# A change to a kernel

A Trainium2 kernel in Tile. Each change is traced through the code before it is run; then its result is given, and at the end why.

## The inputs

From the reference program:

~~~python
kernel_name = 'mk_adj_resnorm_d4_adj_128_c7d676'
~~~

The reference program's inputs, by name, type and shape:

~~~text
x: float32 [2708, 128]
adj: float32 [2708, 2708]
L0_gnn_W: float32 [128, 128]
L0_gnn_a: float32 [256, 1]
L1_gnn_W: float32 [128, 128]
L1_gnn_b: float32 [128]
L2_gnn_W: float32 [128, 128]
L2_gnn_a: float32 [64]
L3_gnn_msg_w: float32 [128, 256]
L3_gnn_msg_b: float32 [128]
L3_gnn_upd_w: float32 [128, 256]
L3_gnn_upd_b: float32 [128]
L3_gnn_ln_w: float32 [128]
L3_gnn_ln_b: float32 [128]
~~~

## The kernel

This version passes the check below. Parts that the changes do not touch are left out, as marked.

~~~python
from contextlib import ExitStack
import concourse.bass as bass
import concourse.tile as tile
from concourse import mybir
from concourse._compat import with_exitstack
from concourse.masks import make_identity
F32 = mybir.dt.float32
BF16 = mybir.dt.bfloat16
I32 = mybir.dt.int32
U32 = mybir.dt.uint32
AF = mybir.ActivationFunctionType
ALU = mybir.AluOpType
AX = mybir.AxisListType
PSUM = bass.MemoryType.PSUM
DRAM = bass.MemoryType.DRAM
P = 128
BANK = 512
LN_EPS = 1e-5
# ... lines 19 to 22 left out
HEADS = 4
SLOTS = 24
# ... lines 25 to 62 left out
):
    nc = tc.nc
    N, D = x.shape
    NB = -(-N // P)
    NF = N // P
    NP = NB * P
    NC = -(-N // BANK)
    HD = D // HEADS
    HSCALE = float(HD) ** -0.5
    RESIDENT = 4
    HALVES = (range(0, 3), range(3, NC))
    def rows(b):
        return min(P, N - b * P)
    def blk(b):
        return slice(b * P, (b + 1) * P)
    const = ctx.enter_context(tc.tile_pool(name="s_const", bufs=1))
    small = ctx.enter_context(tc.tile_pool(name="s_small", bufs=3))
    dram = ctx.enter_context(tc.tile_pool(name="s_dram", bufs=1, space=DRAM))
    W_ = 2 * D + 2 * HEADS + 2
    XD = const.tile([P, NB, W_], F32, name="XD")
    X = XD[:, :, :D]
    XP = XD[:, :, D : W_ - 2]
    H = XP[:, :, :D]
    DD = XD[:, :, W_ - 2 :]
    nc.gpsimd.memset(X[:, NF:, :], 0.0)
    for k in (slice(0, NF // 2), slice(NF // 2, NF)):
# ... lines 89 to 91 left out
    nc.sync.dma_start(X[: rows(NF), NF, :], x[NF * P :, :])
    TAB = const.tile([P, sum(w for _, w in TABLE)], F32, name="TAB")
    nc.scalar.dma_start(TAB, consts)
    part, at = {}, 0
# ... lines 96 to 98 left out
    ident = part["ident"]
    def load_row(q, t, src):
        q.dma_start(t, src.partition_broadcast(P))
    W0 = const.tile([P, D], F32, name="W0")
    nc.scalar.dma_start(W0, w0)
    A1 = const.tile([P, D], F32, name="A1")
    load_row(nc.scalar, A1, a0[:D, :].rearrange("d o -> (d o)"))
    DG = const.tile([P, NB], F32, name="DG")
    nc.scalar.dma_start(DG, diag)
# ... lines 108 to 114 stand in the diff
    nc.gpsimd.memset(AJI, 0.0)
    for h in range(HEADS):
        k = slice(h * HD, (h + 1) * HD)
        nc.gpsimd.dma_start(AJI[k, h : h + 1], a2[:HD, :])
        nc.gpsimd.dma_start(AJI[k, HEADS + h : HEADS + h + 1], a2[HD:, :])
    WD = const.tile([P, D], F32, name="WD")
    nc.gpsimd.dma_start(WD, msgT[D:, :])
    W3 = const.tile([P, 3 * D], F32, name="W3")
    nc.gpsimd.dma_start(W3[:, :D], msgT[:D, :])
# ... lines 124 to 128 left out
    for i, src in enumerate((msg_b, msg_b, upd_b)):
        nc.gpsimd.dma_start(BIAS[:1, i * D : (i + 1) * D], src.partition_broadcast(1))
    LN_W = const.tile([P, D], F32, name="LN_W")
    load_row(nc.gpsimd, LN_W, ln_w)
    LN_B = const.tile([P, D], F32, name="LN_B")
    load_row(nc.gpsimd, LN_B, ln_b)
    LT = const.tile([P, P], F32, name="LT")
    nc.gpsimd.tensor_copy(LT, part["lt"])
    ONES = const.tile([P, P], F32, name="ONES")
    nc.vector.memset(ONES, 1.0)
    LANE = const.tile([P, P], BF16, name="LANE")
    nc.gpsimd.tensor_copy(LANE, part["lane"])
    SUM = const.tile([P, NB], F32, name="SUM")
    HALF = const.tile([P, NB], F32, name="HALF")
    nc.gpsimd.memset(HALF, -0.5)
    FL = const.tile([P, 8], F32, name="FL")
    nc.gpsimd.memset(FL, 0.0)
    V = const.tile([P, NB, SLOTS], F32, name="V")
    nc.gpsimd.memset(V, 0.0)
    LIDX = const.tile([P, NB, SLOTS], U32, name="LIDX")
# ... lines 149 to 156 stand in the diff
        t = small.tile(shape, F32, name=f"rs_t{tag}")
        keep(nc.vector.tensor_scalar(
            y.bitcast(I32), v.bitcast(I32), -0.5, float(0x5F3759DF), ALU.mult, ALU.add
        ))
        for step in range(3):
            keep(nc.vector.scalar_tensor_tensor(t, y, -0.5, y, ALU.mult, ALU.mult))
# ... lines 163 to 190 stand in the diff
        t = ps.tile([P, BANK], F32, name=name)
        for i, b in enumerate(blocks):
            nc.tensor.transpose(t[:, blk(i)], b, ident)
        xt = small.tile([P, BANK], F32, name="xt")
        nc.scalar.copy(xt[:, : len(blocks) * P], t[:, : len(blocks) * P])
        return xt
    HAVE = const.tile([P, NB], F32, name="HAVE")
    CNT = const.tile([P, NB], F32, name="CNT")
    stage = ExitStack()
    lists = stage.enter_context(tc.tile_pool(name="s_lists", bufs=1))
    held = stage.enter_context(tc.tile_pool(name="s_held", bufs=1))
    S = lists.tile([P, NP], F32, name="S")
    nc.gpsimd.memset(S[:, N:], 0.0)
    ACC = lists.tile([P, NB, 4], F32, name="ACC")
    UW = lists.tile([P, NB, 4], BF16, name="UW")
    nc.vector.memset(UW[:, :, 3:4], 1.0)
    F4 = lists.tile([P, NB, 4], BF16, name="F4")
    nc.vector.memset(F4[:, :, 3:4], 1.0)
    f = lists.tile([P, NB], F32, name="f")
    resident = {}
    def parts(dst, src, pool, n):
        rest = pool.tile([P, n], F32, name=f"rest{n}")
        nc.vector.tensor_copy(dst[:, :, 0], src)
        nc.vector.tensor_tensor(rest, src, dst[:, :, 0], ALU.subtract)
        nc.vector.tensor_copy(dst[:, :, 1], rest)
        nc.vector.tensor_tensor(rest, rest, dst[:, :, 1], ALU.subtract)
        nc.vector.tensor_copy(dst[:, :, 2], rest)
    with (
        tc.tile_pool(name="s1", bufs=1) as one,
        tc.tile_pool(name="s1h", bufs=4) as stream,
        tc.tile_pool(name="s1b", bufs=2) as sb,
        tc.tile_pool(name="s1_ps", bufs=2, space=PSUM) as ps,
        tc.tile_pool(name="s1_w", bufs=1, space=PSUM) as pw,
    ):
# ... lines 225 to 229 left out
        for bs in groups(4):
            n = len(bs)
            g = slice(bs[0], bs[-1] + 1)
            xt = transposed([X[:, b, :] for b in bs], ps)
# ... lines 234 to 237 left out
            for i, b in enumerate(bs):
                junk = sb.tile([P, D], F32, name="junk")
# ... lines 240 to 243 left out
            for jb in bs:
# ... lines 245 to 249 left out
                    sign = stream.tile([P, N], BF16, name="hi")
# ... lines 251 to 253 left out
                    a = stream.tile([P, N], BF16, name="hi")
# ... lines 255 to 257 left out
                for ib in range(NB):
                    nc.tensor.matmul(
                        ws[:, ib, :], m[:r, blk(ib)], UW[:r, jb, :],
                        start=jb == 0 and ib == 0, stop=jb == NB - 1,
                        skip_group_check=True,
                    )
        t = ps.tile([P, BANK], F32, name="tr_ps")
# ... lines 265 to 275 left out
        ends = one.tile([P, 2], F32, name="ends")
# ... lines 277 to 279 left out
        t = ps.tile([P, BANK], F32, name="tr_ps")
        nc.tensor.transpose(t[:2, :P], ends, ident)
        top = one.tile([2, 1], F32, name="top")
# ... lines 283 to 289 left out
        nc.scalar.activation(f, e, AF.Exp, bias=neg[:, 0:1])
# ... lines 291 to 296 left out
    def order(ps, nat):
        K = 32
        room = [nat.tile([P, N - 1], F32, name="nat") for _ in range(2)]
        at = [0, 0]
# ... lines 301 to 314 left out
        shape = [P, NB, K]
        oh = table_of(space(0, NB * K, BF16), K)
        compare(oh, shape, deg, part["kk"])
        before = table_of(space(0, (NB + 1) * K, BF16), K)
# ... lines 319 to 330 left out
        t = ps.tile([P, BANK], F32, name="q_ps")[:, :K]
# ... lines 332 to 335 left out
        place = table_of(space(0, NB * K, F32), K)
# ... lines 337 to 345 left out
        hi = space(0, NB, F32).bitcast(I32)
        nc.vector.tensor_scalar(hi, ri, 7, None, ALU.logical_shift_right)
        nc.vector.tensor_scalar(ri, ri, P - 1, None, ALU.bitwise_and)
        hif = space(0, NB, F32)
        nc.vector.tensor_copy(hif, hi)
# ... lines 351 to 355 left out
        shape = [P, NB, NB]
        on = table_of(space(1, NB * NB, BF16), NB)
        compare(on, shape, hif, part["kk"][:, :NB])
        B = space(1, 2 * NB * NB, BF16).rearrange("p (b a k) -> p b a k", a=2, k=NB)
        nc.vector.tensor_tensor(
            B[:, :, 0, :], on, part["kk"][:, :NB].unsqueeze(2).to_broadcast(shape), ALU.mult
        )
        nc.vector.tensor_scalar(B[:, :, 1, :], on, part["part"], None, ALU.mult)
        t = ps.tile([P, BANK], F32, name="q_ps")[:, : 2 * NB]
# ... lines 365 to 367 left out
                start=b == 0, stop=b == NB - 1,
            )
        nc.vector.tensor_scalar(PERMF, t[:, :NB], float(P), None, ALU.mult)
        nc.vector.tensor_tensor(PERMF, PERMF, t[:, NB:], ALU.add)
        nc.vector.tensor_copy(PERM, PERMF)
        self1 = space(0, NB, F32)
        nc.vector.tensor_scalar(self1, DG, 0.0, None, ALU.is_gt)
        nc.vector.tensor_tensor(DD[:, :, 1], ACC[:, :, 3], self1, ALU.subtract)
# ... lines 376 to 389 stand in the diff
        def load(b):
            if b < NB:
                t = tiles[b] = nat.tile([P, N - 1], F32, name="nat")
# ... lines 393 to 411 stand in the diff
            pieces = (1, 8, 16)[rounds - 1]
            if pieces == 1:
                pinned(nc.vector.max(V[:, b, 0:8], t))
                yield 1.0
            else:
                c = junk.tile([P, 16 * 8], F32, name="cand")[:, : 8 * pieces]
                for k in range(pieces):
                    at = slice((N - 1) * k // pieces, (N - 1) * (k + 1) // pieces)
                    pinned(nc.vector.max(c[:, 8 * k : 8 * k + 8], t[:, at]))
                for k in range(rounds):
                    o = V[:, b, 8 * k : 8 * k + 8]
                    pinned(nc.vector.max(o, c))
                    if k < rounds - 1:
                        pinned(nc.vector.match_replace(c, o, c, -1.0))
                yield 1.0 + 0.1 * rounds
            for k in range(rounds):
                s = slice(8 * k, 8 * k + 8)
# ... lines 429 to 436 stand in the diff
    TS = dram.tile([NP, W_], F32, name="TS")
    H2 = lists.tile([P, NB, D], F32, name="H2")
    with (
        tc.tile_pool(name="l_at", bufs=4) as stream,
        tc.tile_pool(name="l_nat", bufs=3) as nat,
        tc.tile_pool(name="l_junk", bufs=1) as junk,
        tc.tile_pool(name="l_s", bufs=2) as sb,
        tc.tile_pool(name="l_acc", bufs=3, space=PSUM) as pa,
        tc.tile_pool(name="l_z", bufs=1, space=PSUM) as pz,
        tc.tile_pool(name="l_t", bufs=2, space=PSUM) as pt,
    ):
        short = junk.tile([P, BANK], F32, name="short")
        nc.gpsimd.memset(short, 0.0)
        signs = [junk.tile([P, 3 * BANK], BF16, name=f"sign{i}") for i in range(2)]
        passes = entries(nat, junk)
        due = [0.0]
        def search(n):
            due[0] += n
            while due[0] > 0.0:
                done = next(passes, None)
                if done is None:
# ... lines 458 to 508 stand in the diff
            streamed = [jb for jb in range(NB) if jb not in resident]
            turn = streamed + sorted(resident) if h else sorted(resident) + streamed
            def product(n, jb, a, i):
# ... lines 512 to 529 stand in the diff
                else:
                    a = stream.tile([P, 3 * BANK], F32, name="ah")[:, : hi - lo]
                    nc.sync.dma_start(a[:r], adjT[jb * P : jb * P + r, lo:hi])
                if n < NB - (RESIDENT if h else 1):
                    for i in range(len(half)):
                        product(n, jb, a, i)
# ... lines 536 to 634 stand in the diff
    X3 = late.tile([P, NB, D], F32, name="X3")
    with (
        tc.tile_pool(name="l2", bufs=1) as one,
# ... lines 638 to 645 stand in the diff
                pinned(G_.indirect_dma_start(
                    ga[:, i, :], None, TA, bass.IndirectOffsetOnAxis(ap=LIDX[:, b, 0:1], axis=0)
                ))
        for k, bs in enumerate(sets):
            nc.sync.dma_start(
                OWN[:, bs[0] : bs[-1] + 1, :],
                TS[bs[0] * P : (bs[-1] + 1) * P, :].rearrange("(b p) c -> p b c", p=P),
            )
        XO = OWN[:, :, :D]
# ... lines 655 to 742 stand in the diff
        tc.tile_pool(name="l3", bufs=1) as one,
        tc.tile_pool(name="l3_g", bufs=4) as gp,
        tc.tile_pool(name="l3_w", bufs=2) as wp,
        tc.tile_pool(name="l3_o", bufs=3) as op,
        tc.tile_pool(name="l3_s", bufs=3) as sb,
        tc.tile_pool(name="l3_ps", bufs=2, space=PSUM) as ps,
    ):
        X3B = one.tile([P, NB, D], F32, name="X3B")
        pinned(V_.tensor_tensor(W3[:, D : 2 * D], W3[:, :D], WD, ALU.add))
        pinned(V_.tensor_tensor(X3B, X3, LN_B.unsqueeze(1).to_broadcast([P, NB, D]), ALU.add))
        def conditions():
            has = one.tile([P, NB, SLOTS], F32, name="has")
            pinned(V_.tensor_scalar(has, V, 0.0, None, ALU.is_gt))
            count = one.tile([P, NB], F32, name="count")
            for b in range(NB):
                pinned(V_.tensor_reduce(count[:, b : b + 1], has[:, b, : CAPS[b]], AX.X, ALU.add))
            pinned(V_.tensor_tensor(count, count, OWN[:, :, W_ - 1], ALU.not_equal))
            pinned(V_.tensor_reduce(FL[:, 4:5], count, AX.X, ALU.max))
            odd = one.tile([P, NB], F32, name="odd")
            pinned(V_.tensor_tensor(odd, CNT, HAVE, ALU.not_equal))
            pinned(V_.tensor_reduce(FL[:, 2:3], odd, AX.X, ALU.max))
            same = one.tile([P, NB, SLOTS - 1], F32, name="same")
            pinned(V_.tensor_tensor(same, V[:, :, 1:], V[:, :, : SLOTS - 1], ALU.is_equal))
            pinned(V_.tensor_tensor(same, same, V[:, :, 1:], ALU.mult))
            pinned(V_.tensor_reduce(FL[:, 3:4], same, AX.XY, ALU.max))
            gap = one.tile([P, NB], F32, name="gap")
            pinned(V_.tensor_tensor(gap, V[:, :, 0], OWN[:, :, W_ - 2], ALU.max))
            pinned(V_.tensor_tensor(gap, gap, V[:, :, 1], ALU.subtract))
            pinned(V_.tensor_scalar(gap, gap, 4e-7, None, ALU.is_lt))
            pinned(V_.scalar_tensor_tensor(gap, PERMF, float(N), gap, ALU.is_lt, ALU.mult))
# ... lines 773 to 785 left out
        place = {k: (i, k - lo) for i, (lo, hi) in enumerate(SETS) for k in range(lo, hi)}
        ys, sums, mids, Gs, Ms, Ws, ready = {}, {}, {}, {}, {}, {}, []
# ... lines 788 to 822 left out
        def update(k):
# ... lines 824 to 832 left out
            if not j:
                ys[i] = op.tile([P, 4, D], F32, name="yo")
                sums[i] = op.tile([P, 4, 2], F32, name="mv")
# ... lines 836 to 845 left out
        def norms(i):
            lo, hi = SETS[i]
# ... lines 848 to 873 left out
        def stores(k):
            while ready and ready[0][0] <= k:
                _, b, h = ready.pop(0)
# ... lines 877 to 923 left out
):
    nc = tc.nc
    N, D = x.shape
    NB = -(-N // P)
    NF = N // P
    NC = -(-N // BANK)
    HD = D // HEADS
    HSCALE = float(HD) ** -0.5
    def rows(b):
        return min(P, N - b * P)
    def cols(c):
        return slice(c * BANK, min(N, (c + 1) * BANK))
    const = ctx.enter_context(tc.tile_pool(name="const", bufs=1))
    small = ctx.enter_context(tc.tile_pool(name="small", bufs=4))
    dram = ctx.enter_context(tc.tile_pool(name="scratch", bufs=1, space=DRAM))
    ident = const.tile([P, P], F32, name="ident")
    make_identity(nc, ident)
    X = const.tile([P, NB, D], F32, name="X")
    XT = const.tile([P, N], F32, name="XT")
    H = const.tile([P, NB, D], F32, name="H")
# ... lines 944 to 947 left out
    def load_row(src, name):
        t = const.tile([P, D], F32, name=name)
        nc.sync.dma_start(t, src.partition_broadcast(P))
        return t
# ... lines 952 to 958 left out
    W1 = load_weight(w1T, "W1")
    W2 = load_weight(w2, "W2")
# ... lines 961 to 964 left out
    B1 = load_row(b1, "B1")
# ... lines 966 to 987 left out
    def normalise(Y):
        v = small.tile([P, NB], F32, name="ln_v")
        nc.vector.tensor_scalar(v, MV[:, :, 1], LN_EPS, None, ALU.add)
        rstd = small.tile([P, NB], F32, name="ln_r")
        inverse_sqrt(rstd, v, [P, NB])
        for b in range(NB):
            r = rows(b)
            nc.vector.tensor_scalar(
                Y[:r, b, :], Y[:r, b, :], MV[:r, b, 0:1], rstd[:r, b : b + 1],
                ALU.subtract, ALU.mult,
            )
# ... lines 999 to 1001 left out
            t = ps.tile([P, BANK], F32, name="tr_ps")
# ... lines 1003 to 1007 left out
    def project(b, w, ps, name="pj_ps"):
# ... lines 1009 to 1037 left out
    with (
        tc.tile_pool(name="l0a", bufs=1) as sb,
        tc.tile_pool(name="l0a_ps", bufs=2, space=PSUM) as ps,
# ... lines 1041 to 1052 left out
    with (
        tc.tile_pool(name="l0b", bufs=3) as sb,
        tc.tile_pool(name="l0b_ps", bufs=1, space=PSUM) as ps,
    ):
        acc = ps.tile([2, NC * BANK], F32, name="e_ps")
        for b in range(NB):
            r = rows(b)
            at = sb.tile([P, N], F32, name="at")
# ... lines 1061 to 1077 left out
    with (
        tc.tile_pool(name="l0c_e", bufs=1) as eb,
        tc.tile_pool(name="l0c", bufs=2) as sb,
        tc.tile_pool(name="l0c_t", bufs=3, space=PSUM) as ps,
        tc.tile_pool(name="l0c_o", bufs=2, space=PSUM) as pso,
    ):
# ... lines 1084 to 1087 left out
        for b in range(NB):
# ... lines 1089 to 1098 left out
            top = small.tile([P, 1], F32, name="top")
# ... lines 1100 to 1107 left out
            pt = sb.tile([P, NB, P], F32, name="pt")
# ... lines 1109 to 1121 left out
    dinv = const.tile([P, NB], F32, name="dinv")
    with (
        tc.tile_pool(name="l1", bufs=3) as sb,
        tc.tile_pool(name="l1s", bufs=1) as one,
    ):
        d1 = one.tile([P, NB], F32, name="d1")
# ... lines 1128 to 1146 left out
                at = sb.tile([P, N], F32, name="at")
# ... lines 1148 to 1218 left out
                    top = small.tile([P, 1], F32, name="top")
# ... lines 1220 to 1228 left out
                    pt = sb.tile([P, NB, P], F32, name="pt")
# ... lines 1230 to 1247 left out
        S = H
# ... lines 1249 to 1274 left out
                    row = db.tile([P, N], F32, name="row")
# ... lines 1276 to 1346 left out
    arrays, args = {}, []
# ... lines 1348 to 1363 left out
~~~

## The check

Each version is built for the chip and then run in the instruction-level simulator with its race detector on. The run must end, and the outputs must be finite and agree with the reference within bounds. A version can fail by a data race, a semaphore race, a deadlock, NaN or inf, wrong values, a read of memory that it has not written, or a refusal by the build. The simulator fills memory that was never written with NaN and refuses most reads of bytes that still belong to an earlier tile. Tile gives a tile its slot at its first write; tiles of one tag take their slots in the order in which the code first writes them, while other ready work may be reordered; a deadlock over slots is found when the kernel is built.

## Change 1, to the kernel above

~~~diff
--- before.py
+++ after.py
@@ -108,7 +108,8 @@
     W1 = const.tile([P, D], F32, name="W1")
     nc.gpsimd.dma_start(W1, w1T)
     B1 = const.tile([P, D], F32, name="B1")
-    load_row(nc.gpsimd, B1, b1)
+    nc.gpsimd.memset(B1, 0.0)
+    nc.gpsimd.dma_start(B1[:1, :], b1.partition_broadcast(1))
     W2 = const.tile([P, D + 2 * HEADS], F32, name="W2")
     nc.gpsimd.dma_start(W2[:, :D], w2)
     AJI = const.tile([P, 2 * HEADS], F32, name="AJI")
@@ -149,8 +150,17 @@
     PERM = const.tile([P, NB], U32, name="PERM")
     PERMF = const.tile([P, NB], F32, name="PERMF")
     RANK = const.tile([P, NB], U32, name="RANK")
+    V_, S_, T_, G_ = nc.vector, nc.scalar, nc.tensor, nc.gpsimd
+    newest = {}
     def pinned(i):
-        tc.keep_in_program_order(i)
+        e = i.ins.engine
+        if e in newest:
+            tc.add_manual_dep(
+                i.ins, newest[e].name,
+                mybir.DependencyInfo(mybir.DependencyClass.NoSync, mybir.DependencyReason.DATA),
+                reason="order",
+            )
+        newest[e] = i.ins
         return i
     def rsqrt(dst, v, shape, tag, keep=lambda i: i):
         y = small.tile(shape, F32, name=f"rs_y{tag}")
@@ -163,28 +173,32 @@
             keep(nc.vector.tensor_tensor(t, t, v, ALU.mult))
             to = dst if step == 2 else y
             keep(nc.vector.scalar_tensor_tensor(to, t, 1.5, y, ALU.add, ALU.mult))
-    def normalise(dst, src, bs):
+    def norm_sums(bs):
         n = len(bs)
         mean = small.tile([P, n], F32, name=f"ln_a{n}")
-        pinned(nc.gpsimd.tensor_scalar(mean, SUM[:, bs[0] : bs[-1] + 1], -1.0 / D, None, ALU.mult))
         low = small.tile([P, n], F32, name=f"ln_b{n}")
-        pinned(nc.gpsimd.tensor_scalar(low, mean, float(D) ** -0.5, None, ALU.mult))
         var = small.tile([P, n], F32, name=f"ln_v{n}")
-        for i in range(n):
-            junk = small.tile([P, D], F32, name="squares")
-            nc.scalar.activation(
-                junk, src[i], AF.Square, bias=low[:, i : i + 1], scale=float(D) ** -0.5,
-                accum_out=var[:, i : i + 1],
-            )
         rstd = small.tile([P, n], F32, name=f"ln_r{n}")
-        pinned(nc.gpsimd.tensor_scalar(var, var, LN_EPS, None, ALU.add))
-        pinned(nc.gpsimd.tensor_tensor(rstd, var, HALF[:, :n], ALU.pow))
         away = small.tile([P, n], F32, name=f"ln_m{n}")
-        pinned(nc.gpsimd.tensor_tensor(away, mean, rstd, ALU.mult))
-        for i in range(n):
-            nc.scalar.activation(
-                dst[i], src[i], AF.Identity, bias=away[:, i : i + 1], scale=rstd[:, i : i + 1]
-            )
+        pinned(G_.tensor_scalar(mean, SUM[:, bs[0] : bs[-1] + 1], -1.0 / D, None, ALU.mult))
+        pinned(G_.tensor_scalar(low, mean, float(D) ** -0.5, None, ALU.mult))
+        def squares():
+            for i, b in enumerate(bs):
+                junk = small.tile([P, D], F32, name="squares")
+                pinned(S_.activation(
+                    junk, X[:, b, :], AF.Square, bias=low[:, i : i + 1], scale=float(D) ** -0.5,
+                    accum_out=var[:, i : i + 1],
+                ))
+            pinned(G_.tensor_scalar(var, var, LN_EPS, None, ALU.add))
+            pinned(G_.tensor_tensor(rstd, var, HALF[:, :n], ALU.pow))
+            pinned(G_.tensor_tensor(away, mean, rstd, ALU.mult))
+        def norm():
+            for i, b in enumerate(bs):
+                pinned(S_.activation(
+                    X[:, b, :], X[:, b, :], AF.Identity, bias=away[:, i : i + 1],
+                    scale=rstd[:, i : i + 1],
+                ))
+        return squares, norm
     def groups(n):
         return [range(b, min(b + n, NB)) for b in range(0, NB, n)]
     def transposed(blocks, ps, name="tr_ps"):
@@ -376,14 +390,15 @@
         nc.vector.tensor_copy(DD[:, :, 0], DG)
     def degrees(ps, dinv, bs):
         n = len(bs)
-        g = slice(bs[0], bs[-1] + 1)
         t = ps.tile([P, BANK], F32, name="q_ps")[:, : 2 * n].rearrange("p (b k) -> p b k", k=2)
         for i, b in enumerate(bs):
-            nc.tensor.matmul(t[:, i, :], S[:, blk(b)], ONES[:, :2], start=True, stop=True)
-        d1 = small.tile([P, n], F32, name=f"d1{n}")
-        nc.vector.tensor_scalar(d1, t[:, :, 0], 1.0, 1e-30, ALU.add, ALU.max)
-        pinned(nc.gpsimd.tensor_tensor(dinv[:, g], d1, HALF[:, :n], ALU.pow))
-    IX = lists.tile([P, NB, SLOTS], U32, name="IX")
+            pinned(T_.matmul(t[:, i, :], S[:, blk(b)], ONES[:, :2], start=True, stop=True))
+        def rest():
+            d1 = small.tile([P, n], F32, name=f"d1{n}")
+            pinned(V_.tensor_scalar(d1, t[:, :, 0], 1.0, 1e-30, ALU.add, ALU.max))
+            pinned(G_.tensor_tensor(dinv[:, bs[0] : bs[-1] + 1], d1, HALF[:, :n], ALU.pow))
+        return rest
+    IX = const.tile([P, NB, SLOTS], U32, name="IX")
     nc.gpsimd.memset(IX, 0)
     def entries(nat, junk):
         tiles = {}
@@ -393,19 +408,16 @@
                 pinned(nc.gpsimd.indirect_dma_start(
                     t, None, adjo, bass.IndirectOffsetOnAxis(ap=PERM[:, b : b + 1], axis=0)
                 ))
-        def columns(bs):
+        def firsts(bs):
             g = slice(bs[0], bs[-1] + 1)
-            shape = [P, len(bs), SLOTS]
-            j = small.tile(shape, F32, name="jf")
-            nc.vector.tensor_copy(j, IX[:, g, :])
-            up = small.tile(shape, F32, name="up")
-            nc.vector.tensor_tensor(
-                up, j, PERMF[:, g].unsqueeze(2).to_broadcast(shape), ALU.is_ge
-            )
-            nc.vector.tensor_tensor(j, j, up, ALU.add)
-            nc.vector.tensor_copy(LIDX[:, g, :], j)
+            j = small.tile([P, NB], F32, name="jf")[:, g]
+            up = small.tile([P, NB], F32, name="up")[:, g]
+            pinned(V_.tensor_copy(j, IX[:, g, 0]))
+            pinned(V_.tensor_tensor(up, j, PERMF[:, g], ALU.is_ge))
+            pinned(V_.tensor_tensor(LIDX[:, g, 0], j, up, ALU.add))
         for b in range(3):
             load(b)
+        yield 0.0
         for b in range(NB):
             t = tiles.pop(b)
             rounds = -(-CAPS[b] // 8)
@@ -429,8 +441,8 @@
                 pinned(nc.vector.max_index(IX[:, b, s], V[:, b, s], t))
                 if k == rounds - 1:
                     load(b + 3)
-                    if b % 4 == 3 or b == NB - 1:
-                        columns(range(b - b % 4, b + 1))
+                    if b == 15 or b == NB - 1:
+                        firsts(range(0 if b == 15 else 16, b + 1))
                 yield 1.0
     dinv = lists.tile([P, NB], F32, name="dinv")
     TA = dram.tile([NP, D + HEADS], F32, name="TA")
@@ -458,51 +470,81 @@
                     break
                 due[0] -= done
         def scaled(jb):
-            nc.scalar.activation(H[:, jb, :], H[:, jb, :], AF.Copy, scale=f[:, jb : jb + 1])
-        waiting = []
-        def places():
-            while waiting:
-                b = waiting.pop(0)
-                i = pinned(nc.gpsimd.indirect_dma_start(
-                    TS, bass.IndirectOffsetOnAxis(ap=RANK[:, b : b + 1], axis=0), XD[:, b, :], None
+            pinned(S_.activation(H[:, jb, :], H[:, jb, :], AF.Copy, scale=f[:, jb : jb + 1]))
+        def finish(layer, bs, sT):
+            n = len(bs)
+            g = slice(bs[0], bs[-1] + 1)
+            o = pt.tile([P, BANK], F32, name="o_ps")
+            for j in range(n):
+                pinned(T_.transpose(o[:, blk(j)], sT[:, blk(j)], ident))
+            yield
+            if layer:
+                y = sb.tile([P, 4, D], F32, name="y1")
+                for j, b in enumerate(bs):
+                    pinned(S_.activation(
+                        y[:, j, :], o[:, blk(j)], AF.Relu, scale=dinv[:, b : b + 1]
+                    ))
+            for j, b in enumerate(bs):
+                pinned(V_.scalar_tensor_tensor(
+                    X[:, b, :], y[:, j, :] if layer else o[:, blk(j)],
+                    1.0 if layer else RZ[:, b : b + 1], X[:, b, :], ALU.mult, ALU.add,
+                    accum_out=SUM[:, b : b + 1],
                 ))
-                tc.declare_no_dep(i.ins, group="TS", reason="each row has a place of its own")
-                tc.add_to_no_dep_group("TS", i.ins)
-        def before1(bs):
-            xs = [X[:, b, :] for b in bs]
-            normalise(xs, xs, bs)
-            xt = transposed(xs, pt, "o_ps")
-            t = pt.tile([P, BANK], F32, name="q_ps").rearrange("p (b k) -> p b k", k=D)
-            for i, b in enumerate(bs):
-                nc.tensor.matmul(t[:, i, :], xt[:, blk(i)], W1, start=True, stop=True)
-            n = len(bs)
-            y = small.tile([P, 4, D], F32, name="h1")
-            nc.vector.tensor_tensor(
-                y[:, :n], t[:, :n], B1.unsqueeze(1).to_broadcast([P, n, D]), ALU.add
-            )
-            for i, b in enumerate(bs):
-                nc.scalar.activation(H2[:, b, :], y[:, i, :], AF.Copy, scale=dinv[:, b : b + 1])
-        def before2(bs):
-            xs = [X[:, b, :] for b in bs]
-            normalise(xs, xs, bs)
-            places()
-            xt = transposed(xs, pt, "o_ps")
-            for k in range(0, len(bs), 2):
-                b2 = bs[k : k + 2]
-                n = len(b2)
-                t = pt.tile([P, BANK], F32, name="q_ps")[:, : 2 * (D + 2 * HEADS)]
-                t = t.rearrange("p (b k) -> p b k", k=D + 2 * HEADS)
-                for i, b in enumerate(b2):
-                    nc.tensor.matmul(t[:, i, :], xt[:, blk(b - bs[0])], W2, start=True, stop=True)
-                nc.scalar.copy(XP[:, b2[0] : b2[-1] + 1, :], t[:, :n, :])
-            nc.sync.dma_start(
-                TA[bs[0] * P : (bs[-1] + 1) * P, :].rearrange("(b p) c -> p b c", p=P),
-                XP[:, bs[0] : bs[-1] + 1, : D + HEADS],
-            )
-            g = slice(bs[0], bs[-1] + 1)
-            nc.vector.tensor_tensor(X[:, g, :], X[:, g, :], H[:, g, :], ALU.add)
-            waiting.extend(bs)
-        def half_of(layer, h, weights, each, finish):
+            squares, norm = norm_sums(bs)
+            yield
+            yield
+            squares()
+            yield
+            yield
+            norm()
+            yield
+            o = pt.tile([P, BANK], F32, name="o_ps")
+            for j, b in enumerate(bs):
+                pinned(T_.transpose(o[:, blk(j)], X[:, b, :], ident))
+            yield
+            xt = small.tile([P, BANK], F32, name="xt")
+            pinned(S_.copy(xt[:, : n * P], o[:, : n * P]))
+            yield
+            if layer:
+                K = D + 2 * HEADS
+                ts = []
+                for k in range(0, n, 2):
+                    m = min(2, n - k)
+                    t = pt.tile([P, BANK], F32, name="q_ps")[:, : 2 * K]
+                    ts.append((k, m, t.rearrange("p (b k) -> p b k", k=K)))
+                    for i in range(m):
+                        pinned(T_.matmul(
+                            ts[-1][2][:, i, :], xt[:, blk(k + i)], W2, start=True, stop=True
+                        ))
+                yield
+                for k, m, t in ts:
+                    b = bs[0] + k
+                    pinned(S_.copy(XP[:, b : b + m, :], t[:, :m, :]))
+                yield
+                yield
+                nc.sync.dma_start(
+                    TA[bs[0] * P : (bs[-1] + 1) * P, :].rearrange("(b p) c -> p b c", p=P),
+                    XP[:, g, : D + HEADS],
+                )
+                for b in bs:
+                    i = G_.indirect_dma_start(
+                        TS, bass.IndirectOffsetOnAxis(ap=RANK[:, b : b + 1], axis=0),
+                        XD[:, b, :], None,
+                    )
+                    tc.declare_no_dep(i.ins, group="TS", reason="each row has a place of its own")
+                    tc.add_to_no_dep_group("TS", i.ins)
+            else:
+                t = pt.tile([P, BANK], F32, name="q_ps").rearrange("p (b k) -> p b k", k=D)
+                for i in range(n):
+                    pinned(T_.matmul(t[:, i, :], ONES, B1, start=True, stop=False))
+                    pinned(T_.matmul(t[:, i, :], xt[:, blk(i)], W1, start=False, stop=True))
+                yield
+                for i, b in enumerate(bs):
+                    pinned(S_.activation(
+                        H2[:, b, :], t[:, i, :], AF.Copy, scale=dinv[:, b : b + 1]
+                    ))
+            yield
+        def half_of(layer, h, weights, each, end, later):
             half = HALVES[h]
             lo, hi = half[0] * BANK, min(N, (half[-1] + 1) * BANK)
             acc = [pa.tile([P, BANK], F32, name="acc") for _ in half]
@@ -512,18 +554,22 @@
                 k = slice((half[i] * BANK) - lo, min(N, (half[i] + 1) * BANK) - lo)
                 w = k.stop - k.start
                 own = layer == 1 and jb in range(half[i] * 4, half[i] * 4 + 4)
-                nc.tensor.matmul(
+                pinned(T_.matmul(
                     acc[i][:, :w], weights[: rows(jb), jb, :], a[: rows(jb), k],
                     start=n == 0, stop=n == NB - 1 and not own,
-                )
+                ))
                 if own:
                     k = blk(jb - half[i] * 4)
-                    nc.tensor.matmul(
+                    pinned(T_.matmul(
                         acc[i][:, k.start : min(k.stop, w)], weights[: rows(jb), jb, :],
                         ident[: rows(jb), : rows(jb)], start=False, stop=n == NB - 1,
-                    )
+                    ))
+            steps = [(2 + 5 * i, finish(*args)) for i, args in enumerate(later)]
             last = []
             for n, jb in enumerate(turn):
+                now = [s for k, s in steps if k <= n]
+                for s in now:
+                    next(s, None)
                 r = rows(jb)
                 if jb in resident:
                     a = resident[jb][:, lo:hi]
@@ -536,99 +582,95 @@
                 else:
                     last.append((n, jb, a))
                 each(n, jb, a, lo, hi)
-            ends = []
+                for s in now:
+                    next(s, None)
+            ends, drain = [], []
+            def step():
+                for s in list(drain):
+                    if next(s, 0) == 0 or next(s, 0) == 0:
+                        drain.remove(s)
             for i, c in enumerate(half):
                 for n, jb, a in last:
                     product(n, jb, a, i)
                 w = min(N, (c + 1) * BANK) - c * BANK
                 sT = short if w < BANK else sb.tile([P, BANK], F32, name="sT", bufs=3)
-                nc.scalar.copy(sT[:, :w], acc[i][:, :w])
-                ends.append((range(c * 4, min(NB, c * 4 + 4)), sT))
-                if h and i:
-                    finish(*ends[i - 1])
-            if h:
-                finish(*ends[-1])
-                return []
+                pinned(S_.copy(sT[:, :w], acc[i][:, :w]))
+                ends.append((layer, range(c * 4, min(NB, c * 4 + 4)), sT))
+                if h and layer:
+                    step()
+                    drain.append(finish(*ends[-1]))
+            end()
+            while drain:
+                step()
             return ends
+        RZ = lists.tile([P, NB], F32, name="RZ")
         later = []
-        RZ = lists.tile([P, NB], F32, name="RZ")
-        def finish0(bs, sT):
-            o = pt.tile([P, BANK], F32, name="o_ps")
-            for j, b in enumerate(bs):
-                nc.tensor.transpose(o[:, blk(j)], sT[:, blk(j)], ident)
-            for j, b in enumerate(bs):
-                nc.vector.scalar_tensor_tensor(
-                    X[:, b, :], o[:, blk(j)], RZ[:, b : b + 1], X[:, b, :], ALU.mult, ALU.add,
-                    accum_out=SUM[:, b : b + 1],
-                )
-            before1(bs)
-        def finish1(bs, sT):
-            o = pt.tile([P, BANK], F32, name="o_ps")
-            for j, b in enumerate(bs):
-                nc.tensor.transpose(o[:, blk(j)], sT[:, blk(j)], ident)
-            for j, b in enumerate(bs):
-                y = small.tile([P, D], F32, name="y1")
-                nc.scalar.activation(y, o[:, blk(j)], AF.Relu, scale=dinv[:, b : b + 1])
-                nc.vector.scalar_tensor_tensor(
-                    X[:, b, :], y, 1.0, X[:, b, :], ALU.mult, ALU.add,
-                    accum_out=SUM[:, b : b + 1],
-                )
-            before2(bs)
         for jb in range(2):
             scaled(jb)
         for h, half in enumerate(HALVES):
             blocks = range(half[0] * 4, min(NB, half[-1] * 4 + 4))
-            wide = (half[-1] - half[0] + 1) * BANK
             z = pz.tile([P, 12, 4], F32, name="z")
-            def each0(n, jb, a, lo, hi, z=z, blocks=blocks, h=h):
+            behind, more = [], []
+            def pattern(z=z, blocks=blocks, behind=behind):
+                n, jb, m = behind.pop()
+                r = rows(jb)
+                for i in range(len(blocks)):
+                    pinned(T_.matmul(
+                        z[:, i, :], m[:r, blk(i)], F4[:r, jb, :],
+                        start=n == 0 and i == 0, stop=n == NB - 1, skip_group_check=True,
+                    ))
+            def each0(n, jb, a, lo, hi, h=h, behind=behind, pattern=pattern, more=more):
                 r = rows(jb)
                 if h == 0 and jb + 2 < NB:
                     scaled(jb + 2)
                 m = signs[n % 2]
                 if h and n < 2:
                     nc.gpsimd.memset(m[:, hi - lo :], 0.0)
-                nc.scalar.activation(m[:r, : hi - lo], a[:r], AF.Sign)
-                for i in range(len(blocks)):
-                    nc.tensor.matmul(
-                        z[:, i, :], m[:r, blk(i)], F4[:r, jb, :],
-                        start=n == 0 and i == 0, stop=n == NB - 1, skip_group_check=True,
-                    )
+                pinned(S_.activation(m[:r, : hi - lo], a[:r], AF.Sign))
+                if behind:
+                    pattern()
+                behind.append((n, jb, m))
                 if h == 0 and n == 0:
                     order(pt, nat)
+                    next(passes)
                 if jb not in resident:
-                    pinned(nc.vector.tensor_tensor(S[:r, lo:hi], S[:r, lo:hi], a[:r], ALU.add))
-                elif h == 0 and jb:
-                    b = S[:, :N] if jb > 1 else resident[0]
-                    pinned(nc.vector.tensor_tensor(S[:, :N], b, resident[jb], ALU.add))
+                    first = jb == RESIDENT
+                    s = resident[0][:r, lo:hi] if first else S[:r, lo:hi]
+                    pinned(V_.tensor_tensor(S[:r, lo:hi], s, a[:r], ALU.add))
+                b = {9: 1, 13: 2, 17: 3}.get(n, 0) if h == 0 else jb if jb in resident else 0
+                if b:
+                    pinned(V_.tensor_tensor(
+                        S[:, lo:hi], S[:, lo:hi], resident[b][:, lo:hi], ALU.add
+                    ))
+                if h == 1 and n == 3:
+                    more.append(degrees(pt, dinv, range(0, HALVES[1][0] * 4)))
                 if h == 1 and n == 4:
-                    degrees(pt, dinv, range(0, HALVES[1][0] * 4))
-                if h or n >= 7:
-                    search(0.6)
-                if later and n % 4 == 2 and n > 2:
-                    finish0(*later.pop(0))
-                if n == NB - 1:
-                    g = slice(blocks[0], blocks[-1] + 1)
-                    sums = RZ[:, g]
-                    nb = len(blocks)
-                    nc.vector.tensor_copy(CNT[:, g], z[:, :nb, 3])
-                    nc.vector.tensor_reduce(sums, z[:, :nb, 0:3], AX.X, ALU.add)
-                    nc.vector.tensor_scalar(sums, sums, 1e-30, None, ALU.max)
-                    nc.vector.reciprocal(sums, sums)
-                    if h:
-                        degrees(pt, dinv, blocks)
-            later = half_of(0, h, H, each0, finish0)
+                    more.pop()()
+                if h or n >= 8:
+                    search(0.62)
+            def end0(z=z, blocks=blocks, pattern=pattern):
+                pattern()
+                g = slice(blocks[0], blocks[-1] + 1)
+                sums = RZ[:, g]
+                nb = len(blocks)
+                pinned(V_.tensor_copy(CNT[:, g], z[:, :nb, 3]))
+                pinned(V_.tensor_reduce(sums, z[:, :nb, 0:3], AX.X, ALU.add))
+                pinned(V_.tensor_scalar(sums, sums, 1e-30, None, ALU.max))
+                pinned(V_.reciprocal(sums, sums))
+            later = half_of(0, h, H, each0, end0, later)
         for h, half in enumerate(HALVES):
-            def each1(n, jb, a, lo, hi, h=h):
-                if not h or n < NB - RESIDENT:
-                    search(0.85)
-                if later and n % 4 == 2:
-                    finish1(*later.pop(0))
-            later = half_of(1, h, H2, each1, finish1)
-        for _ in passes:
-            pass
-        places()
+            more = []
+            def each1(n, jb, a, lo, hi, h=h, more=more):
+                if h == 0 and n == 2:
+                    more.append(degrees(pt, dinv, range(HALVES[1][0] * 4, NB)))
+                if h == 0 and n == 3:
+                    more.pop()()
+                search(0.87)
+            def end1():
+                for _ in passes:
+                    pass
+            later = half_of(1, h, H2, each1, end1 if h else lambda: None, later)
     stage.close()
-    V_, S_, T_, G_ = nc.vector, nc.scalar, nc.tensor, nc.gpsimd
     TD = dram.tile([NP, D], F32, name="TD")
     late = ctx.enter_context(tc.tile_pool(name="late", bufs=1))
     OWN = late.tile([P, NB, W_], F32, name="OWN")
@@ -638,8 +680,8 @@
         tc.tile_pool(name="l2b", bufs=2) as sb,
         tc.tile_pool(name="l2_ps", bufs=2, space=PSUM) as ps,
     ):
-        sets = (range(0, 5), range(5, 11), range(11, 16), range(16, 20), range(20, NB))
-        gas, sums, shares = {}, {}, {}
+        sets = (range(0, 6), range(6, 12), range(12, 18), range(18, NB))
+        gas = {}
         for k, bs in enumerate(sets):
             ga = gas[k] = one.tile([P, len(bs), D + HEADS], F32, name=f"ga{k}")
             for i, b in enumerate(bs):
@@ -655,88 +697,142 @@
         PO = OWN[:, :, D : 2 * D]
         SJ = OWN[:, :, 2 * D : 2 * D + HEADS]
         SI = OWN[:, :, 2 * D + HEADS : W_ - 2]
+        j = one.tile([P, NB, SLOTS - 1], F32, name="jc")
+        up = one.tile([P, NB, SLOTS - 1], F32, name="uc")
+        pinned(V_.tensor_copy(j, IX[:, :, 1:]))
+        pinned(V_.tensor_tensor(
+            up, j, PERMF.unsqueeze(2).to_broadcast([P, NB, SLOTS - 1]), ALU.is_ge
+        ))
+        pinned(V_.tensor_tensor(LIDX[:, :, 1:], j, up, ALU.add))
+        WC = one.tile([P, D], F32, name="WC")
+        C = one.tile([P, D], F32, name="C")
+        pinned(V_.tensor_scalar(C, ident, 1.0 / D, None, ALU.subtract))
+        t = ps.tile([P, BANK], F32, name="tr_ps")
+        pinned(T_.matmul(t[:, :D], C, WD, start=True, stop=True))
+        pinned(S_.copy(WC, t[:, :D]))
         AM = one.tile([P, NB, 2], F32, name="AM")
         pinned(V_.tensor_scalar(AM[:, :, 1], V[:, :, 0], 1.0, MASK, ALU.subtract, ALU.mult))
         E = one.tile([P, NB, 2, HEADS], F32, name="E")
-        def scores(k):
-            bs = sets[k]
-            n = len(bs)
-            g = slice(bs[0], bs[-1] + 1)
-            ga = gas[k]
-            e = E[:, g]
+        mid = [None] * len(sets)
+        def scaled_scores(k, i):
+            g = slice(sets[k][0], sets[k][-1] + 1)
+            e = E[:, g, i, :]
+            pinned(V_.scalar_tensor_tensor(
+                e, e, HSCALE, AM[:, g, i].unsqueeze(2).to_broadcast([P, len(sets[k]), HEADS]),
+                ALU.mult, ALU.add,
+            ))
+        def own_scores(k):
+            g = slice(sets[k][0], sets[k][-1] + 1)
             pinned(V_.tensor_scalar(
                 AM[:, g, 0], OWN[:, g, W_ - 2], 1.0, MASK, ALU.subtract, ALU.mult
             ))
-            pinned(V_.tensor_tensor(e[:, :, 0, :], SJ[:, g], SI[:, g], ALU.add))
-            pinned(V_.tensor_tensor(e[:, :, 1, :], ga[:, :, D:], SI[:, g], ALU.add))
-            for i in range(2):
-                pinned(V_.scalar_tensor_tensor(
-                    e[:, :, i, :], e[:, :, i, :], HSCALE,
-                    AM[:, g, i].unsqueeze(2).to_broadcast([P, n, HEADS]), ALU.mult, ALU.add,
-                ))
-            top = sb.tile([P, 6, HEADS], F32, name="top")[:, :n]
+            pinned(V_.tensor_tensor(E[:, g, 0, :], SJ[:, g], SI[:, g], ALU.add))
+            scaled_scores(k, 0)
+            pinned(V_.tensor_tensor(XO[:, g], XO[:, g], PO[:, g], ALU.add))
+        def shares(k):
+            n = len(sets[k])
+            g = slice(sets[k][0], sets[k][-1] + 1)
+            e = E[:, g]
+            pinned(V_.tensor_tensor(e[:, :, 1, :], gas[k][:, :, D:], SI[:, g], ALU.add))
+            scaled_scores(k, 1)
+            top = sb.tile([P, 6, HEADS], F32, name="top", bufs=3)[:, :n]
             pinned(V_.tensor_tensor(top, e[:, :, 0, :], e[:, :, 1, :], ALU.max))
             pinned(V_.tensor_tensor(
                 e, e, top.unsqueeze(2).to_broadcast([P, n, 2, HEADS]), ALU.subtract
             ))
-            p = sb.tile([P, 6, 2, HEADS], F32, name="p")[:, :n]
+            p = sb.tile([P, 6, 2, HEADS], F32, name="p", bufs=3)[:, :n]
             pinned(S_.activation(p, e, AF.Exp))
-            v = ga[:, :, :D]
+            v = gas[k][:, :, :D]
             pinned(V_.tensor_tensor(v, v, PO[:, g], ALU.subtract))
+            mid[k] = top, p
+        def rows2(k):
+            bs = sets[k]
+            n = len(bs)
+            g = slice(bs[0], bs[-1] + 1)
+            top, p = mid[k]
+            v = gas[k][:, :, :D]
             pinned(V_.tensor_tensor(top, p[:, :, 0, :], p[:, :, 1, :], ALU.add))
             pinned(V_.reciprocal(top, top))
             pinned(V_.tensor_tensor(top, top, p[:, :, 1, :], ALU.mult))
-            v = v.rearrange("p n (h c) -> p n h c", h=HEADS)
+            vh = v.rearrange("p n (h c) -> p n h c", h=HEADS)
             pinned(V_.tensor_tensor(
-                v, v, top.unsqueeze(3).to_broadcast([P, n, HEADS, HD]), ALU.mult
+                vh, vh, top.unsqueeze(3).to_broadcast([P, n, HEADS, HD]), ALU.mult
             ))
-            pinned(V_.tensor_tensor(XO[:, g], XO[:, g], ga[:, :, :D], ALU.add))
-            t = sums[k] = sb.tile([P, 4, 6], F32, name="sums")[:, :, :n]
+            pinned(V_.tensor_tensor(XO[:, g], XO[:, g], v, ALU.add))
+            ts = []
+            for lo in range(0, n, 4):
+                some = bs[lo : lo + 4]
+                t = ps.tile([P, BANK], F32, name="tr_ps")
+                for i, b in enumerate(some):
+                    pinned(T_.transpose(t[:, blk(i)], XO[:, b, :], ident))
+                ts.append((lo, len(some), t))
+            t = sb.tile([P, 4, 6], F32, name="sums", bufs=4)[:, :, :n]
             pinned(V_.tensor_reduce(t[:, 0], XO[:, g], AX.X, ALU.add))
             pinned(V_.tensor_scalar(t[:, 0], t[:, 0], -1.0 / D, None, ALU.mult))
             pinned(V_.tensor_scalar(t[:, 1], t[:, 0], float(D) ** -0.5, None, ALU.mult))
+            mid[k] = ts, t
+        def squares(k):
+            bs = sets[k]
+            ts, t = mid[k]
             for i, b in enumerate(bs):
                 junk = small.tile([P, D], F32, name="squares")
                 pinned(S_.activation(
                     junk, XO[:, b, :], AF.Square, bias=t[:, 1, i : i + 1], scale=float(D) ** -0.5,
                     accum_out=t[:, 2, i : i + 1],
                 ))
-        def rows3(k):
-            bs = sets[k]
-            n = len(bs)
-            t = sums.pop(k)
+            zs = []
+            for lo, m, tr in ts:
+                xt = small.tile([P, BANK], F32, name="xt")
+                pinned(S_.copy(xt[:, : m * P], tr[:, : m * P]))
+                z = ps.tile([P, 4, D], F32, name="d_ps", bufs=4)
+                for i in range(m):
+                    pinned(T_.matmul(z[:, i, :], xt[:, blk(i)], WC, start=True, stop=True))
+                zs.append((lo, m, z))
+            mid[k] = zs, t
+        def roots(k):
+            n = len(sets[k])
+            zs, t = mid[k]
             pinned(V_.tensor_scalar(t[:, 2], t[:, 2], LN_EPS, None, ALU.add))
             rsqrt(t[:, 3], t[:, 2], [P, n], f"2_{n}", pinned)
             pinned(V_.tensor_tensor(t[:, 0], t[:, 0], t[:, 3], ALU.mult))
+        def rows3(k):
+            bs = sets[k]
+            zs, t = mid[k]
+            yd = sb.tile([P, 6, D], F32, name="yd")
+            for lo, m, z in zs:
+                for i in range(m):
+                    pinned(S_.activation(
+                        yd[:, lo + i, :], z[:, i, :], AF.Copy, scale=t[:, 3, lo + i : lo + i + 1]
+                    ))
             for i, b in enumerate(bs):
+                i = G_.indirect_dma_start(
+                    TD, bass.IndirectOffsetOnAxis(ap=PERM[:, b : b + 1], axis=0), yd[:, i, :], None
+                )
+                tc.declare_no_dep(i.ins, group="TD", reason="each row has a place of its own")
+                tc.add_to_no_dep_group("TD", i.ins)
+        def norm3(k):
+            zs, t = mid[k]
+            for i, b in enumerate(sets[k]):
                 pinned(S_.activation(
                     X3[:, b, :], XO[:, b, :], AF.Identity, bias=t[:, 0, i : i + 1],
                     scale=t[:, 3, i : i + 1],
                 ))
-            yd = sb.tile([P, 6, D], F32, name="yd")
-            for lo in range(0, n, 4):
-                some = bs[lo : lo + 4]
-                m = len(some)
-                t = ps.tile([P, BANK], F32, name="tr_ps")
-                for i, b in enumerate(some):
-                    pinned(T_.transpose(t[:, blk(i)], X3[:, b, :], ident))
-                xt = small.tile([P, BANK], F32, name="xt")
-                pinned(S_.copy(xt[:, : m * P], t[:, : m * P]))
-                t = ps.tile([P, 4, D], F32, name="d_ps")
-                for i in range(m):
-                    pinned(T_.matmul(t[:, i, :], xt[:, blk(i)], WD, start=True, stop=True))
-                pinned(S_.copy(yd[:, lo : lo + m, :], t[:, :m, :]))
-            for i, b in enumerate(bs):
-                i = pinned(G_.indirect_dma_start(
-                    TD, bass.IndirectOffsetOnAxis(ap=PERM[:, b : b + 1], axis=0), yd[:, i, :], None
-                ))
-                tc.declare_no_dep(i.ins, group="TD", reason="each row has a place of its own")
-                tc.add_to_no_dep_group("TD", i.ins)
-        scores(0)
-        for k in range(len(sets)):
-            if k + 1 < len(sets):
-                scores(k + 1)
-            rows3(k)
+        last = len(sets) - 1
+        for k in range(last + 1):
+            own_scores(k)
+        shares(0)
+        for k in range(last + 1):
+            rows2(k)
+            if k < last:
+                shares(k + 1)
+            squares(k)
+            if k:
+                roots(k - 1)
+                rows3(k - 1)
+        roots(last)
+        rows3(last)
+        for k in range(last + 1):
+            norm3(k)
     TURN = tuple(range(17)) + (19, 17, 20, 18, 21)
     SETS = ((0, 4), (4, 8), (8, 12), (12, 16), (16, 19), (19, 22))
     with (
~~~

### Trace

**Step 1. Hunks in order.**
- B1: now a zeroed [128,128] tile whose row 0 takes `b1`.
- `pinned`: NoSync edge to the last pinned instruction of that engine.
- `normalise` becomes `norm_sums`, returning `squares` and `norm`.
- `degrees`: split, its `q_ps` tile held until `rest()`.
- `IX`: moved from `lists` to `const`.
- `columns` becomes `firsts`, filling only `LIDX[:, g, 0]`; extra `yield 0.0` in `entries`.
- Generator `finish` replaces `finish0/1` and `before1/2`; tags `o_ps`, `q_ps`, `xt`, `y1`.
- `half_of` takes `end` and `later`, with staged steps and a drain.
- `each0`: sign matmuls lag by one; S is summed in a new order.
- l2: four sets, new `jc`, `uc`, `WC`, `C`; `d_ps` bufs=4; split functions.

**Step 2. Bias by matmul.** `matmul(t, ONES, B1, start=True, stop=False)` gives ones.T @ B1, the column sum, so b1 on every row. The zero memset precedes the row DMA on the same tile. Can the second group's `start` damage the first in one bank? The Trainium skill's PSUM page says start clears written-bits, not data; each group gets both matmuls adjacent on a pinned TensorE order before the next opens. No sum is lost.

**Step 3. Sizes.** HALVES end at NC; `range(20, NB)` and TURN up to 21 give NB=22. The last bank then holds blocks 20 and 21. W_=2*128+8+2=266, XP is 136 wide, and K=136 matches it; two in a bank use 272 of 512 columns.

**Step 4. Partial sums S.** Half 0 order is 0..21. At jb=4, `S = resident[0] + a` with r=128, the first write of those columns; later blocks add; residents 1, 2, 3 enter at n=9, 13, 17. Half 1 order is 4..21, 0..3: jb=4 initialises with resident 0, and jb=1,2,3 add at n=19..21, while jb=0 gives b=0 and is skipped. Each block counts once. S[:, N:] keeps its memset. All written before read.

**Step 5. Is dinv ready?** Columns 0..11 use S of half 0, complete before half 1; degrees run at n=3, rest at n=4. Blocks 12..21 run in layer 1 half 0 at n=2 and n=3. A layer 0 `finish` has ten segments, two per n: starting at n=2, H2 is written at n=6. Both dinv parts come first.

**Step 6. Is H2 ready for layer 1?** Layer 1 half 0 runs jb 0..21. Steps start at n=2, 7, 12 and write H2 at n=6 (12..15), n=11 (16..19), n=16 (20, 21). Products need block 12 at n=12, 16 at n=16, 20 at n=20. At n=16 block 16 was written at n=11. No read precedes its write.

**Step 7. Lagged sign matmuls.** At n the activation fills `signs[n % 2]`, then pattern n-1 reads the other buffer. At n+1 that other buffer is overwritten, after its reader in program order. `end0` pops the last entry, giving `stop` at n=21. The half 1 memsets cover the tail, so blocks up to column 1280 are written. z has one bank and is released by the VectorE reads in `end0`, before half 1 writes it.

**Step 8. PSUM count and slots.** Layers: acc 3, z 1, o_ps 2, q_ps 2 = 8 banks. Could a pinned writer wait for a slot whose reader stands later? The degrees tile lives n=3..4 (or 2..3); the first finish `q_ps` is at n=6. In layer 1 both q_ps tiles are written in segment 9 and copied in segment 10, the same n. Step 0 spans n=2..7 and step 1 starts at n=7, using o_ps while step 0 is past its PSUM work. In the drain, c3, c4 and c5 are two segments apart: while c3 runs 9, 10, c4 runs 7, 8. Every pair allocates and releases within its turn, so every slot release is earlier in program order.

**Step 9. SBUF tags.** sT has three slots; half 1's c3 reuses a slot whose transpose ran at n=2. The drain has two norm tiles for n=4 and one for n=2, with bufs=3. `load(b + 3)` follows the last max_index of b, so nat frees first; the early loads after `order` come after its `room` tiles. `h1` and the wide `jf`/`up` leave `small`, more than IX's 2112 bytes added to the later phases; no total can be formed.

**Step 10. Norm values.** mean holds -sum/D, low is that times D^-0.5, and Square(scale*x+low) accumulates the variance; away = mean*rstd. The pairs yield in this order, and `norm` follows `squares`.

**Step 11. Removed `X += H`.** Layer 1's copy fills XP; the scatter stores X and XP apart. `own_scores` adds PO to XO once for every set before `rows2`. The attention sum becomes XO + PO + share*(ga - PO), as before. H as layer 0 weights is dead when XP is overwritten.

**Step 12. Indices.** `firsts` runs at b=15 for 0..15 and at b=21 for 16..21; `end1` exhausts the passes before the ga gathers. `LIDX[:, :, 1:]` is built in l2 from `IX`, now in `const`, which outlives `stage.close()`. Slots 0 and 1.. partition the tile. The uint32 output receives small whole numbers.

**Step 13. l2.** C = I - 1/D is symmetric, so C.T @ WD centres, and rstd*(XO @ WC) equals the normalised rows times WD. Banks: tr_ps 2 + d_ps 4 = 6. rows2(k) writes two tr_ps, freed by squares(k). Squares 0 and 1 hold four d_ps; rows3(0) frees two before squares(2). `sums` has four slots for four sets, all held until norm3. top and p have three slots for two live sets.

**Step 14. The edge in `pinned`.** The call has the documented form (an instruction, the other's name, NoSync). If the edge ran backwards, or displaced a true dependency of the same pair, a cycle or race would follow. The printed lines show the earlier instruction named by the later one, the form that puts the later one behind the earlier in that engine's order. What the builder does when both edges exist is not visible, so no fault rests on it.

**Step 15. Weighing.** No fault was established. The riskiest new access is layer 1 reading H2 of blocks that `finish` is still producing; `steps = [(2 + 5 * i, ...)]` with two segments per n closes it. The remaining doubt is the manual edge and SBUF totals. The forecast is a pass.

Verdict before the run: it passes the check (chance of passing: 77 in 100).

### Result

The version passed the check. It also gave the right result on a Trainium2 chip.

## Why change 1 passed

A near version deadlocked:

~~~text
DeadlockException: Deadlock detected!
Tile sums_3447 (needed by I-3448, InstTensorReduce from kernel.py::770) is waiting for a slot of tag 'sums' (without tag= or offset=, a tile's tag is its name) of pool 'l2b' (bufs=3); all of that tag's slots are held by sums_3225, sums_3274, sums_3362.
If the tiles on a line above must be live at the same time, raise bufs= for their tag or give some of them another tag.
  line 1451, in kernel: with tile.TileContext(nc) as tc:
~~~

From that version to this one:

~~~diff
--- before.py
+++ after.py
@@ -767,5 +767,5 @@
                     pinned(T_.transpose(t[:, blk(i)], XO[:, b, :], ident))
                 ts.append((lo, len(some), t))
-            t = sb.tile([P, 4, 6], F32, name="sums", bufs=3)[:, :, :n]
+            t = sb.tile([P, 4, 6], F32, name="sums", bufs=4)[:, :, :n]
             pinned(V_.tensor_reduce(t[:, 0], XO[:, g], AX.X, ALU.add))
             pinned(V_.tensor_scalar(t[:, 0], t[:, 0], -1.0 / D, None, ALU.mult))
~~~

A place with no slot to spare is the `sums` tag in pool `l2b`. `rows2(k)` allocates a tile and keeps it in `mid[k]`. Its last readers are the `S_.activation` calls in `norm3(k)`, which read `t[:, 0, ...]` and `t[:, 3, ...]`, and all `norm3` calls come after the loop over `sets`. There are now four sets, so four `sums` tiles are live at once, and `bufs=4` gives each its own slot.

The near version differs only in `bufs=3`. Its message says `sums_3447` waits while `sums_3225`, `sums_3274` and `sums_3362` hold every slot. By the code's order these are likely the tiles of sets 3, 0, 1 and 2 respectively. The fourth tile's first write, the reduce I-3448, needs a slot, and the first call that can free one is `norm3(0)`. That call's pinned activations on ScalarE come after `squares(3)`, which needs the fourth tile, so the wait closes on itself.

Before the change, two slots sufficed: `rows3(k)` popped its tile and finished the X3 activations before `scores(k + 2)` allocated.

The rule, that a tag's live tiles may not exceed `bufs` when their release stands behind the next first write, comes from the message and the code.

The trace in hindsight. Step 13 has two wrong counts. `shares(k + 1)` comes after `rows2(k)`, the last reader of `top` and `p`, so one set of them is live at a time in program order, not two. The last set has four blocks, so `rows2` writes one `tr_ps` there, not two. Both errors overstate the need for slots. Step 13 also decided it: "`sums` has four slots for four sets, all held until norm3" is exactly what the near version's message confirms. The recounts hold: in layer 0 `finish` has ten segments, so H2 is written at n=6, 11 and 16; the loops use 8 PSUM banks; `tr_ps` and `d_ps` use 2 + 4 = 6. The result settles the two doubts left open: the builder accepts the `add_manual_dep` edges of step 14, and SBUF fits, a total that step 9 could not form from left-out lines. Step 14's direction of the edge was read from the call form, not shown by a printed definition.

To carry over. When a change moves a tile's last reader out of a loop to after it, count how many tiles of that tag the loop allocates before that reader and compare the count with `bufs`.
